# A change to a kernel

A Trainium2 kernel in Tile for eight cores. Each change is traced through the code before it is run; then its result is given, and at the end why.

## The inputs

From the reference program:

~~~python
kernel_name = 'mk_vit_tower_cls_d1_tok_img768_r4_7d6f1a'
~~~

The reference program's inputs, by name, type and shape, before any split over the cores:

~~~text
x: bfloat16 [16, 3, 96, 96]
cls_tok: bfloat16 [1, 1, 192]
L0_tok_ln_gamma: bfloat16 [3840]
L0_tok_ln_beta: bfloat16 [3840]
L0_tok_W: bfloat16 [3840, 192]
L0_tok_b: bfloat16 [192]
L0_attn_w_q: bfloat16 [192, 192]
L0_attn_b_q: bfloat16 [192]
L0_attn_w_k: bfloat16 [192, 192]
L0_attn_b_k: bfloat16 [192]
L0_attn_w_v: bfloat16 [192, 192]
L0_attn_b_v: bfloat16 [192]
L0_attn_w_o: bfloat16 [192, 192]
L0_attn_b_o: bfloat16 [192]
L0_attn_bias_table: bfloat16 [257, 12]
L0_ffn_router_w: bfloat16 [192, 8]
L0_ffn_w_gate: bfloat16 [8, 192, 192]
L0_ffn_w_up: bfloat16 [8, 192, 192]
L0_ffn_w_down: bfloat16 [8, 192, 192]
L0_ffn_ws_gate: bfloat16 [192, 768]
L0_ffn_ws_up: bfloat16 [192, 768]
L0_ffn_ws_down: bfloat16 [768, 192]
L0_ffn_sg_w: bfloat16 [192, 1]
L0_ffn_sg_b: bfloat16 [1]
~~~

## The kernel

This version passes the check below. Lines that stand in the diff are not repeated here, as marked.

~~~python
import numpy as np
import ml_dtypes
from concourse import bass, mybir
from concourse.libnrt import ArmIdentity, get_dma_mask_from_physical
BF = mybir.dt.bfloat16
F16 = mybir.dt.float16
F32 = mybir.dt.float32
AF = mybir.ActivationFunctionType
ALU = mybir.AluOpType
# ... lines 10 to 27 stand in the diff
    i2 = np.zeros((128, 37))
    for b in range(2):
        for q in range(37):
            for k in range(37):
                negblk[64 * b + q, 64 * b + k] = -1
            j2bd[64 * b + q, 64 * b + 36 - q] = 1
# ... lines 34 to 267 stand in the diff
        Bt2 = st([NT, 37], BF, "Bt2")
        V.tensor_scalar(Bt2[:], tb32[:], 1.0 / 12, None, op0=ALU.mult)
        Btbd = st([NT, NT], BF, "Btbd")
# ... lines 271 to 393 stand in the diff
        V.max(v8[:], lg[:, 0:8])
        nb = st([NT, 1], F32, "nb")
        V.tensor_scalar(nb[:], v8[:, 0:1], v8[:, 1:2], -0.5, op0=ALU.add, op1=ALU.mult)
        mk = st([NT, 8], F32, "mk")
        V.tensor_scalar(mk[:], lg[:, 0:8], v8[:, 1:2], None, op0=ALU.is_ge)
        t8 = st([NT, 8], F32, "t8")
# ... lines 400 to 473 stand in the diff
~~~

## The check

Each version is built for the chip and then run in the instruction-level simulator with its race detector on. The run must end, and the outputs must be finite and agree with the reference within bounds. A version can fail by a data race, a semaphore race, a deadlock, NaN or inf, wrong values, a read of memory that it has not written, or a refusal by the build. The simulator fills memory that was never written with NaN and refuses most reads of bytes that still belong to an earlier tile. Tile gives a tile its slot at its first write; tiles of one tag take their slots in the order in which the code first writes them, while other ready work may be reordered; a deadlock over slots is found when the kernel is built.

## Change 1, to the kernel above

~~~diff
--- before.py
+++ after.py
@@ -10,18 +10,19 @@
 AX = mybir.AxisListType
 EPS = 1e-5
 NT = 101
+SLOT = {(0, -1): 0, (0, 0): 1, (0, 1): 2, (0, 2): 3, (-1, 0): 4, (-1, 1): 5, (1, 0): 6, (1, 1): 7}
 def input_shard_spec():
     return {"x": (("core_a", "core_b", "hbm"), None, None, None)}
 def _consts():
-    tok = [64 * b + q for b in range(2) for q in range(37)]
-    parts = {}
-    parts["ident"] = np.eye(128)
-    s = np.zeros((128, 36))
+    c0 = np.zeros((36, 38))
     for b in range(2):
         for c in range(3):
             for i in range(6):
-                s[b * 18 + c * 6 + i, c * 12 + b * 6 + i] = 1
-    parts["sel36"] = s
+                p = b * 18 + c * 6 + i
+                c0[p, c * 12 + b * 6 + i] = 1
+                c0[p, 36] = i > 0
+                c0[p, 37] = i < 5
+    parts = {"ident": np.eye(128)}
     negblk = np.zeros((128, NT))
     j2bd = np.zeros((128, NT))
     j2 = np.zeros((128, 37))
@@ -34,234 +35,267 @@
             j2[64 * b + q, 36 - q] = 1
             i2[64 * b + q, q] = 1
     parts["negblk"], parts["j2bd"], parts["j2"], parts["i2"] = negblk, j2bd, j2, i2
-    hm = np.zeros((128, 6))
-    for r in range(96):
-        hm[r, r // 16] = 1
-    parts["hmask"] = hm
     up = np.zeros((128, 4))
     up[0, 1] = up[1, 2] = 1
     parts["up"] = up
-    hal = np.zeros((128, 2))
-    for p in range(36):
-        hal[p, 0] = 0.0 if p % 6 == 0 else 1.0
-        hal[p, 1] = 0.0 if p % 6 == 5 else 1.0
-    parts["halo"] = hal
-    sele = np.zeros((128, 12 * 128))
-    for n in range(1536):
-        sele[n // 192, n] = 1
+    patch = np.zeros(128)
+    for b in range(2):
+        patch[64 * b + 1 : 64 * b + 37] = 1
+    sele = np.zeros((8, 12, 128))
+    for j in range(6):
+        for c in range(2):
+            for p in range(128):
+                sele[(256 * j + 2 * p + c) // 192, 2 * j + c, p] = 1
     offs, cols, o = {}, [], 0
     for k, v in parts.items():
         offs[k] = (o, v.shape[1])
         cols.append(v)
         o += v.shape[1]
-    cb = np.concatenate(cols, axis=1).astype(ml_dtypes.bfloat16)
-    selt = np.zeros((72, NT), np.float32)
-    for b in range(2):
-        for n in range(36):
-            selt[b * 36 + n, 64 * b + 1 + n] = 1
-    patch = selt.sum(0)
-    cl = np.zeros((3, NT), np.float32)
-    cl[2] = 1 - patch
-    cc = np.zeros((NT, 2), np.float32)
-    cc[:, 0] = 1 - patch
-    cc[:, 1] = EPS * (1 - patch)
-    cf = np.zeros((128, 2 * NT + 2), np.float32)
-    cf[:72, :NT] = selt
-    cf[:3, NT : 2 * NT] = cl
-    cf[:NT, 2 * NT :] = cc
-    return cb, offs, cf, sele[:8].astype(ml_dtypes.bfloat16)
+    b16 = lambda a: a.astype(ml_dtypes.bfloat16)
+    cf = np.stack([np.where(patch > 0, EPS, 1.0), patch, 1 - patch], 1).astype(np.float32)[:NT]
+    return b16(c0), b16(np.concatenate(cols, axis=1)), offs, cf, b16(sele.reshape(8, 1536))
 def kernel(tc, ins, outs):
     nc = tc.nc
     V, S, G, T, SP = nc.vector, nc.scalar, nc.gpsimd, nc.tensor, nc.sync
-    cb_np, offs, cf_np, sele_np = _consts()
+    c0_np, cb_np, offs, cf_np, se_np = _consts()
+    c0_d = nc.inline_tensor(c0_np)
     cb_d = nc.inline_tensor(cb_np)
     cf_d = nc.inline_tensor(cf_np)
-    se_d = nc.inline_tensor(sele_np)
+    se_d = nc.inline_tensor(se_np)
     I = ins
     x = I["x"]
-    with tc.sbuf_pool(name="sb", bufs=1) as sb, tc.psum_pool(name="ps", bufs=1) as ps:
+    phys = {a.logical: a for a in (ArmIdentity(n, n=128) for n in range(128))}
+    with tc.sbuf_pool(name="sb", bufs=1) as sb, tc.psum_pool(name="ps", bufs=1) as ps, tc.manual_schedule():
         def st(shape, dt, name):
             return sb.tile(shape, dt, name=name)
         def pt(shape, bank, name, dt=F32):
             return ps.tile(shape, dt, name=name, tag=f"b{bank}")
-        X = st([36, 16, 98], BF, "X")
+        X = st([36, 1540], BF, "X")
         XH = st([36, 2, 96], BF, "XH")
         Xb = st([36, 6, 18, 16], BF, "Xb")
         Xl = st([36, 6, 16, 16], BF, "Xl")
         Xr = st([36, 6, 16, 16], BF, "Xr")
+        C0 = st([36, 38], BF, "C0")
         CB = st([128, cb_np.shape[1]], BF, "CB")
-        CF = st([128, cf_np.shape[1]], F32, "CF")
+        CF = st([NT, 3], F32, "CF")
+        I16 = st([128, 128], F16, "I16")
+        I32 = st([128, 128], F32, "I32")
         SELE = st([8, 12, 128], BF, "SELE")
         gam = st([128, 30], BF, "gam")
         bet = st([128, 30], BF, "bet")
+        gp = st([128, 30], BF, "gp")
+        gbt = st([128, 30, 4], BF, "gbt")
         W = st([128, 30, 192], BF, "W")
         Gt = st([128, 30, 128], F16, "Gt")
-        raw = st([128, 24 * 72 + 56], BF, "raw")
-        sq = st([128, 24 * 72 + 56], BF, "sq")
+        raw = st([128, 24, 128], BF, "raw")
+        Rb = st([2, 192], BF, "Rb")
         wn = {k: st([96, 2, 192], BF, "wn" + k) for k in "qkvo"}
-        wT = {k: st([96, 2, 192], BF, "wT" + k) for k in "qkvo"}
-        rows = st([1, 4, 192], BF, "rows")
-        Rb = st([2, 192], BF, "Rb")
-        gbt = st([128, 30, 4], BF, "gbt")
+        wT = {k: st([96, 2, 12, 32], BF, "wT" + k) for k in "qk"}
+        wT.update({k: st([96, 2, 192], BF, "wT" + k) for k in "vo"})
+        rowp = st([1, 2, 12, 32], BF, "rowp")
+        rowd = st([1, 2, 192], BF, "rowd")
         ones = st([1, 128], BF, "ones")
-        ones2 = st([128, 2], BF, "ones2")
+        gap = st([1, 128], BF, "gap")
+        den = st([1, 12, 17], BF, "den")
+        zz = st([128, 512], BF, "zz")
+        pw = st([128, 2], F32, "pw")
+        junk = st([1, 1], F32, "junk")
         wg = {k: st([96, 2, 1536], BF, "w" + k) for k in ("g", "u")}
         wsg = {k: st([96, 2, 768], BF, "ws" + k) for k in ("g", "u")}
-        wd = st([128, 12, 192], BF, "wd")
-        wsd = st([128, 6, 192], BF, "wsd")
-        rw = st([96, 2, 9], BF, "rw")
+        wd = st([128, 6, 2, 192], BF, "wd")
+        wsd = st([128, 3, 2, 192], BF, "wsd")
+        rw = st([96, 2, 8], BF, "rw")
+        sgw = st([96, 2], BF, "sgw")
+        rw32 = st([96, 2, 9], F32, "rw32")
         sgb = st([1, 9], BF, "sgb")
         tab = st([NT, 37, 12], BF, "tab")
+        H = st([128, 18, 128], BF, "H")
         every = st([NT, 8, 192], BF, "every")
         def C(name, p=128):
             o, n = offs[name]
             return CB[0:p, o : o + n]
-        V.memset(X[:, :, 0:1], 0.0)
-        V.memset(X[:, :, 97:98], 0.0)
+        xr = x.rearrange("b c (i p) w -> (b c i) (p w)", p=16)
+        Wr = I["L0_tok_W"].rearrange("(p k) d -> p k d", k=30)
+        row = lambda name: I[name].rearrange("(o d) -> o d", o=1)
+        half = lambda name: I[name].rearrange("(c p) d -> p c d", p=96)
+        par = lambda name: I[name].rearrange("(p c) d -> p c d", c=2)
+        pieces = [(0, 12), (12, 24), (24, 30)]
+        V.memset(zz[:], 0.0)
+        V.memset(X[:, 0:1], 0.0)
+        V.memset(X[:, 1537:1540], 0.0)
         V.memset(XH[:], 0.0)
         V.memset(ones[:], 1.0)
-        V.memset(ones2[:, 0:1], 1.0)
-        V.memset(ones2[:, 1:2], 2.0)
-        pw = st([128, 2], F32, "pw")
-        G.memset(pw[:, 0:1], -0.5)
-        G.memset(pw[:, 1:2], 0.5)
-        G.memset(gbt[:], 0.0)
-        G.memset(tab[:], 0.0)
-        G.memset(Gt[:], 0.0)
-        G.memset(sgb[:], 0.0)
-        G.memset(raw[:, 24 * 72 :], 0.0)
-        G.memset(sq[:, 24 * 72 :], 0.0)
-        xr = x.rearrange("b c (i p) w -> (b c i) p w", p=16)
-        SP.dma_start(out=X[:, :, 1:97], in_=xr)
-        S.dma_start(out=XH[1:36, 0], in_=xr[0:35, 15, :])
-        G.dma_start(out=XH[0:35, 1], in_=xr[1:36, 0, :])
-        S.dma_start(out=CB[:], in_=cb_d[:, :])
+        V.memset(gbt[:], 0.0)
+        V.memset(Gt[:].rearrange("p k (b q) -> p (k b) q", b=2)[:, :, 37:64], 0.0)
+        V.memset(Gt[:, :, 0::64], 0.0)
+        V.memset(raw[:].rearrange("p k (b q) -> p (k b) q", b=2)[:, :, 37:64], 0.0)
+        V.memset(raw[:, :, 0::64], 0.0)
+        V.memset(raw[:, :, 101:102], 1.0)
+        SP.dma_start(out=X[:, 1:1537], in_=xr)
+        S.dma_start(out=C0[:], in_=c0_d[:, :])
+        SP.dma_start(out=W[:, 0:12], in_=Wr[:, 0:12])
+        S.dma_start(out=XH[1:36, 0], in_=xr[0:35, 1440:1536])
+        S.dma_start(out=XH[0:35, 1], in_=xr[1:36, 0:96])
         S.dma_start(out=gam[:], in_=I["L0_tok_ln_gamma"].rearrange("(p k) -> p k", k=30))
         S.dma_start(out=bet[:], in_=I["L0_tok_ln_beta"].rearrange("(p k) -> p k", k=30))
-        Wr = I["L0_tok_W"].rearrange("(p k) d -> p k d", k=30)
-        for k0 in range(0, 30, 10):
-            SP.dma_start(out=W[:, k0 : k0 + 10], in_=Wr[:, k0 : k0 + 10])
+        for a, b in pieces[1:]:
+            SP.dma_start(out=W[:, a:b], in_=Wr[:, a:b])
+        G.dma_start(out=CB[:], in_=cb_d[:, :])
         G.dma_start(out=CF[:], in_=cf_d[:, :])
+        G.dma_start(out=Rb[0:1], in_=row("L0_tok_b"))
+        G.dma_start(out=Rb[1:2], in_=I["cls_tok"].rearrange("a b d -> (a b) d"))
+        G.memset(tab[:], 0.0)
+        bt = I["L0_attn_bias_table"][92:129, :]
+        for b in range(2):
+            G.dma_start(out=tab[64 * b : 64 * b + 37], in_=bass.AP(bt.tensor, bt.offset, [[12, 37], [12, 37], [1, 12]]))
         for k in "qk":
-            G.dma_start(out=wn[k][:], in_=I["L0_attn_w_" + k].rearrange("(c p) d -> p c d", p=96))
-        for n, k in enumerate("qkvo"):
-            G.dma_start(out=rows[0:1, n], in_=I["L0_attn_b_" + k].rearrange("(o d) -> o d", o=1))
-        G.dma_start(out=Rb[0:1], in_=I["L0_tok_b"].rearrange("(o d) -> o d", o=1))
-        G.dma_start(out=Rb[1:2], in_=I["cls_tok"].rearrange("a b d -> (a b) d"))
-        bt = I["L0_attn_bias_table"]
-        for b in range(2):
-            src = bt[92:129, :].copy() if False else bt[92 : 92 + 37, :]
-            src = bass.AP(src.tensor, src.offset, [[12, 37], [12, 37], [1, 12]])
-            G.dma_start(out=tab[64 * b : 64 * b + 37], in_=src)
+            SP.dma_start(out=wn[k][:], in_=half("L0_attn_w_" + k))
+        G.memset(rowp[:], 0.0)
+        for n, k in enumerate("qk"):
+            G.dma_start(out=rowp[0:1, n, :, 0:16], in_=I["L0_attn_b_" + k].rearrange("(o h d) -> o h d", o=1, d=16))
+        for n, k in enumerate("vo"):
+            G.dma_start(out=rowd[0:1, n], in_=row("L0_attn_b_" + k))
         for k in "vo":
-            SP.dma_start(out=wn[k][:], in_=I["L0_attn_w_" + k].rearrange("(c p) d -> p c d", p=96))
+            SP.dma_start(out=wn[k][:], in_=par("L0_attn_w_" + k))
+        SP.dma_start(out=rw[:], in_=par("L0_ffn_router_w"))
+        SP.dma_start(out=sgw[:], in_=I["L0_ffn_sg_w"].rearrange("(p c) e -> p (c e)", c=2))
         for k, n in (("g", "gate"), ("u", "up")):
-            SP.dma_start(out=wsg[k][:], in_=I["L0_ffn_ws_" + n].rearrange("(c p) h -> p c h", p=96))
-        SP.dma_start(out=rw[:, :, 0:8], in_=I["L0_ffn_router_w"].rearrange("(c p) e -> p c e", p=96))
-        SP.dma_start(out=rw[:, :, 8:9], in_=I["L0_ffn_sg_w"].rearrange("(c p) e -> p c e", p=96))
-        SP.dma_start(out=sgb[:, 8:9], in_=I["L0_ffn_sg_b"].rearrange("(o d) -> o d", o=1))
-        SP.dma_start(out=SELE[:], in_=se_d.rearrange("p (c m) -> p c m", m=128))
+            SP.dma_start(out=wsg[k][:], in_=par("L0_ffn_ws_" + n))
         for k, n in (("g", "gate"), ("u", "up")):
             for c in range(2):
                 SP.dma_start(
                     out=wg[k][:, c].rearrange("p (e h) -> p e h", h=192),
-                    in_=I["L0_ffn_w_" + n][:, 96 * c : 96 * c + 96].rearrange("e p h -> p e h"),
+                    in_=I["L0_ffn_w_" + n].rearrange("e (p c) h -> c p e h", c=2)[c],
                 )
-        SP.dma_start(out=wsd[:], in_=I["L0_ffn_ws_down"].rearrange("(c p) d -> p c d", p=128))
-        SP.dma_start(out=wd[:], in_=I["L0_ffn_w_down"].rearrange("e h d -> (e h) d").rearrange("(c p) d -> p c d", p=128))
-        win = lambda o: X[:, :, 1 + o : 97 + o].rearrange("p r (j q) -> p j r q", q=16)
+        SP.dma_start(out=SELE[:], in_=se_d.rearrange("p (c m) -> p c m", m=128))
+        dn = lambda a: a.rearrange("(j p c) d -> p j (c d)", p=128, c=2)
+        SP.dma_start(out=wsd[:].rearrange("p j c d -> p j (c d)"), in_=dn(I["L0_ffn_ws_down"]))
+        SP.dma_start(out=wd[:].rearrange("p j c d -> p j (c d)"), in_=dn(I["L0_ffn_w_down"].rearrange("e h d -> (e h) d")))
+        S.activation(junk[:], ones[0:1, 0:1], AF.Exp)
+        def spin(bank, n, cols=512):
+            t = pt([128, 512], bank, f"spin{bank}")
+            for _ in range(n):
+                T.matmul(t[:, 0:cols], lhsT=zz[:, 0:128], rhs=zz[:, 0:cols], start=True, stop=True)
+        spin(6, 6)
+        G.memset(pw[:, 0:1], -0.5)
+        G.memset(pw[:, 1:2], 0.5)
+        G.tensor_copy(I16[:], C("ident"))
+        G.memset(sgb[:], 0.0)
+        G.dma_start(out=sgb[:, 8:9], in_=row("L0_ffn_sg_b"))
+        for k in "qk":
+            G.memset(wT[k][:], 0.0)
+        LT = st([NT, 4], F16, "LT")
+        G.tensor_copy(LT[:, 2:3], CF[:, 2:3])
+        win = lambda o: X[:, 1 + o : 1537 + o].rearrange("p (r j q) -> p j r q", r=16, q=16)
         V.tensor_copy(Xb[:, :, 1:17], win(0))
         V.tensor_copy(Xl[:], win(-1))
+        V.memset(Xl[:, 0, :, 0:1], 0.0)
         V.tensor_copy(Xr[:], win(1))
-        for n in range(2):
-            V.tensor_scalar(Xb[:, :, 17 * n], XH[:, n].rearrange("p (j q) -> p j q", q=16), C("halo", 36)[:, n : n + 1], None, op0=ALU.mult)
-        wins = [(0, 0), (0, 1), (0, -1), (0, 2), (-1, 0), (-1, 1), (1, 0), (1, 1)]
-        Tp = [pt([128, 2, 3, 72], n, f"T{n}") for n in range(4)]
-        rawv = raw[:, 0 : 24 * 72].rearrange("p (w n) -> p w n", w=8)
-        sqv = sq[:, 0 : 24 * 72].rearrange("p (w n) -> p w n", w=8)
-        for w, (dy, off) in enumerate(wins):
-            for j in range(6):
-                if off == -1:
-                    lw = Xl[:, j].rearrange("p r q -> p (r q)")[:, 0::2]
-                elif off == 2:
-                    lw = Xr[:, j].rearrange("p r q -> p (r q)")[:, 1::2]
-                else:
-                    lw = Xb[:, j, 1 + dy : 17 + dy].rearrange("p r q -> p (r q)")[:, off::2]
-                T.matmul(
-                    Tp[w // 2][:, w % 2].rearrange("p c (bi j) -> p (c bi) j", j=6)[:, :, j],
-                    lhsT=lw,
-                    rhs=C("sel36", 36),
-                    start=True,
-                    stop=True,
-                )
-            if w % 2:
-                n = w // 2
-                S.activation(rawv[:, 2 * n : 2 * n + 2], Tp[n][:].rearrange("p w c t -> p w (c t)"), AF.Copy)
-        widx = {v: n for n, v in enumerate(wins)}
+        V.memset(Xr[:, 5, :, 15:16], 0.0)
+        for n in range(2):
+            V.tensor_scalar(Xb[:, :, 17 * n], XH[:, n].rearrange("p (j q) -> p j q", q=16), C0[:, 36 + n : 37 + n], None, op0=ALU.mult)
+        for n in range(2):
+            for s, d in ((1, 0), (0, 1), (2, 2)):
+                V.tensor_copy(gp[:, 9 * n + 3 * d : 9 * n + 3 * d + 3], gam[:, 15 * n + 3 * s : 15 * n + 3 * s + 3])
+        for s in (3, 4):
+            V.tensor_copy(
+                gp[:, 18 + 6 * (s - 3) : 24 + 6 * (s - 3)].rearrange("p (a c) -> p a c", c=3),
+                gam[:].rearrange("p (a c) -> p a c", c=15)[:, :, 3 * s : 3 * s + 3],
+            )
         V.tensor_copy(gbt[:, :, 0], gam[:])
         V.tensor_copy(gbt[:, :, 1], bet[:])
-        for p2 in range(2):
-            for s, (dy, dx) in enumerate([(0, 0), (0, -1), (0, 1), (-1, 0), (1, 0)]):
-                w = widx[(dy, p2 + dx)]
-                k = p2 * 15 + s * 3
-                V.tensor_tensor(
-                    Gt[:, k : k + 3].rearrange("p k (b q) -> p k b q", b=2)[:, :, :, 1:37],
-                    rawv[:, w].rearrange("p (c b t) -> p c b t", c=3, b=2),
-                    gam[:, k : k + 3].unsqueeze(2).unsqueeze(3).to_broadcast([128, 3, 2, 36]),
-                    op=ALU.mult,
-                )
-        for n in range(4):
-            V.tensor_tensor(sqv[:, 2 * n : 2 * n + 2], rawv[:, 2 * n : 2 * n + 2], rawv[:, 2 * n : 2 * n + 2], op=ALU.mult)
-        def wtrans(k, bank):
-            p = pt([96, 2, 192], bank, "wt" + k, BF)
-            for ci in range(2):
-                for co in range(2):
-                    T.transpose(p[:, ci, 96 * co : 96 * co + 96], wn[k][:, co, 96 * ci : 96 * ci + 96], C("ident", 96)[:, 0:96])
-            S.copy(wT[k][:], p[:])
-        wtrans("q", 6)
-        wtrans("k", 7)
-        sts = pt([128, 2], 5, "sts")
-        for which, src in ((0, raw), (1, sq)):
-            n = 0
-            for w in range(8):
-                for c in range(3):
-                    wt = 1 if w < 2 else 0
-                    o = (w * 3 + c) * 72
-                    T.matmul(sts[:, which : which + 1], lhsT=src[:, o : o + 128], rhs=ones2[:, wt : wt + 1], start=(n == 0), stop=(n == 23))
-                    n += 1
-        mv = st([72, 2], F32, "mv")
-        V.tensor_scalar(mv[:], sts[0:72], 1.0 / 3840, None, op0=ALU.mult)
-        msq = st([72, 1], F32, "msq")
-        V.tensor_tensor(msq[:], mv[:, 0:1], mv[:, 0:1], op=ALU.mult)
-        var = st([72, 1], F32, "var")
-        V.tensor_tensor(var[:], mv[:, 1:2], msq[:], op=ALU.subtract)
-        V.tensor_scalar(var[:], var[:], 0.0, EPS, op0=ALU.max, op1=ALU.add)
-        sc = st([72, 3], F32, "sc")
-        V.memset(sc[:], 0.0)
-        V.tensor_scalar(sc[:, 0:1], mv[:, 0:1], -1.0, None, op0=ALU.mult)
-        G.tensor_tensor(sc[:, 1:2], var[:], pw[0:72, 1:2], op=ALU.pow)
-        rc = st([72, 2], F32, "rc")
-        G.tensor_tensor(rc[:, 0:1], var[:], pw[0:72, 0:1], op=ALU.pow)
-        V.tensor_scalar(rc[:, 1:2], var[:], EPS, None, op0=ALU.mult)
-        selt = CF[0:72, 0:NT]
-        Lp = pt([3, NT], 6, "Lp")
-        T.matmul(Lp[:], lhsT=sc[:], rhs=selt, start=True, stop=True)
-        L = st([3, NT], F16, "L")
-        V.tensor_tensor(L[:], Lp[:], CF[0:3, NT : 2 * NT], op=ALU.add)
-        rsp = pt([NT, 2], 7, "rsp")
-        T.matmul(rsp[:], lhsT=selt, rhs=rc[:], start=True, stop=True)
-        rs = st([NT, 2], F32, "rs")
-        V.tensor_tensor(rs[:], rsp[:], CF[0:NT, 2 * NT : 2 * NT + 2], op=ALU.add)
+        Gp = pt([NT, NT + 1], 6, "Gp")
         P = pt([NT, 192], 4, "P")
         Rp = pt([3, 192], 5, "Rp")
-        T.matmul(Rp[:], lhsT=C("up", 2)[:, 0:3], rhs=Rb[:], start=True, stop=False)
-        for k0 in range(0, 30, 10):
-            for k in range(k0, k0 + 10):
-                T.matmul(Rp[:], lhsT=gbt[:, k, 0:3], rhs=W[:, k], start=False, stop=(k == 29))
-            for k in range(k0, k0 + 10):
-                T.matmul(P[:], lhsT=Gt[:, k, 0:NT], rhs=W[:, k], start=(k == 0), stop=False)
+        kk = [p2 * 15 + s * 3 + c for p2 in range(2) for s in (1, 0, 2) for c in range(3)]
+        kk += [p2 * 15 + s * 3 + c for s in (3, 4) for p2 in range(2) for c in range(3)]
+        banks = [(1, 2), (0, 3), (4, 5), (6, 7)]
+        off_of = {v: k for k, v in SLOT.items()}
+        gram = []
+        def windows(n):
+            t = pt([128, 2, 3, 72], n, f"T{n}")
+            for m, slot in enumerate(banks[n]):
+                dy, off = off_of[slot]
+                for j in range(6):
+                    if off == -1:
+                        lw = Xl[:, j].rearrange("p r q -> p (r q)")[:, 0::2]
+                    elif off == 2:
+                        lw = Xr[:, j].rearrange("p r q -> p (r q)")[:, 1::2]
+                    else:
+                        lw = Xb[:, j, 1 + dy : 17 + dy].rearrange("p r q -> p (r q)")[:, off::2]
+                    T.matmul(t[:, m].rearrange("p c (bi j) -> p (c bi) j", j=6)[:, :, j], lhsT=lw, rhs=C0[:, 0:36], start=True, stop=True)
+            a, b = banks[n]
+            for m, slot in enumerate(banks[n]):
+                S.activation(
+                    raw[:, 3 * slot : 3 * slot + 3].rearrange("p c (b q) -> p c b q", b=2)[:, :, :, 1:37],
+                    t[:, m].rearrange("p c (b n) -> p c b n", b=2),
+                    AF.Copy,
+                )
+        def stats(slot, first=False, last=False):
+            for c in range(3):
+                r = raw[:, 3 * slot + c]
+                for rep in range(2 if slot in (1, 2) else 1):
+                    T.matmul(Gp[:], lhsT=r[:, 0:NT], rhs=r[:, 0 : NT + 1], start=(first and c == 0 and rep == 0), stop=(last and c == 2))
+        def gmul(k0, slots):
+            n = 3 * slots[1] - 3 * slots[0]
+            V.tensor_tensor(
+                Gt[:, k0 : k0 + n].rearrange("p k (b q) -> p k b q", b=2)[:, :, :, 1:37],
+                raw[:, 3 * slots[0] : 3 * slots[1]].rearrange("p k (b q) -> p k b q", b=2)[:, :, :, 1:37],
+                gp[:, k0 : k0 + n].unsqueeze(2).unsqueeze(3).to_broadcast([128, n, 2, 36]),
+                op=ALU.mult,
+            )
+        def embed(a, b):
+            for n in range(a, b):
+                T.matmul(P[:], lhsT=Gt[:, n, 0:NT], rhs=W[:, kk[n]], start=(n == 0), stop=False)
+        def srows(n):
+            for k in range(*pieces[n]):
+                T.matmul(Rp[:], lhsT=gbt[:, k, 0:3], rhs=W[:, k], start=(k == 0), stop=False)
+        windows(0)
+        windows(1)
+        gmul(0, (0, 3))
+        gmul(9, (1, 4))
+        stats(1, first=True)
+        stats(2)
+        windows(2)
+        gmul(18, (4, 6))
+        windows(3)
+        gmul(24, (6, 8))
+        stats(0)
+        stats(3)
+        srows(0)
+        embed(0, 9)
+        stats(4)
+        stats(5)
+        stats(6)
+        stats(7, last=True)
+        mu = st([NT, 1], F32, "mu")
+        V.tensor_scalar(mu[:], Gp[:, NT : NT + 1], 1.0 / 3840, None, op0=ALU.mult)
+        scr = st([NT, NT], F32, "scr")
+        e2 = st([NT, 1], F32, "e2")
+        V.tensor_tensor_reduce(scr[:], Gp[:, 0:NT], C("ident", NT)[:, 0:NT], 1.0 / 3840, 0.0, ALU.mult, ALU.add, e2[:])
+        msq = st([NT, 1], F32, "msq")
+        V.tensor_tensor(msq[:], mu[:], mu[:], op=ALU.mult)
+        V.tensor_scalar(LT[:, 0:1], mu[:], -1.0, None, op0=ALU.mult)
+        var = st([NT, 1], F32, "var")
+        V.tensor_tensor(var[:], e2[:], msq[:], op=ALU.subtract)
+        V.tensor_scalar(var[:], var[:], 0.0, CF[:, 0:1], op0=ALU.max, op1=ALU.add)
+        sd = st([NT, 1], F32, "sd")
+        G.tensor_tensor(sd[:], var[:], pw[0:NT, 1:2], op=ALU.pow)
+        rs = st([NT, 2], F32, "rs")
+        G.tensor_tensor(rs[:, 0:1], var[:], pw[0:NT, 0:1], op=ALU.pow)
+        V.tensor_scalar(rs[:, 1:2], var[:], EPS, None, op0=ALU.mult)
+        V.tensor_tensor(LT[:, 1:2], sd[:], CF[:, 1:2], op=ALU.mult)
+        srows(1)
+        embed(9, 24)
+        srows(2)
+        T.matmul(Rp[:], lhsT=C("up", 2)[:, 0:3], rhs=Rb[:], start=False, stop=True)
         R = st([3, 192], F16, "R")
         S.copy(R[:], Rp[:])
+        embed(24, 30)
+        Lp = pt([3, NT], 6, "Lp", F16)
+        T.transpose(Lp[:], LT[:, 0:3], I16[0:NT, 0:NT])
+        L = st([3, NT], F16, "L")
+        V.tensor_copy(L[:], Lp[:])
         T.matmul(P[:], lhsT=L[:], rhs=R[:], start=False, stop=True)
         tb32 = st([NT, 37], F32, "tb32")
         V.tensor_reduce(tb32[:], tab[:], AX.X, ALU.add)
@@ -271,123 +305,159 @@
         G.memset(Btbd[:], 0.0)
         for b in range(2):
             G.tensor_copy(Btbd[64 * b : 64 * b + 37, 64 * b : 64 * b + 37], Bt2[64 * b : 64 * b + 37])
-        def layernorm(src, name, rstd_bias):
+        G.memset(gap[:], 0.0)
+        G.memset(gap[:, 37:64], 1.0)
+        G.memset(den[:], 0.0)
+        G.memset(den[:, :, 16:17], 1.0)
+        V16 = st([NT, 12, 17], F16, "V16")
+        G.memset(V16[:, :, 16:17], 1.0)
+        def wtrans(k, bank):
+            p = pt([96, 2, 2, 96], bank, "wt" + k, BF)
+            for ci in range(2):
+                for co in range(2):
+                    T.transpose(p[:, ci, co], wn[k][:, co, ci::2], C("ident", 96)[:, 0:96])
+            if k in "qk":
+                S.copy(wT[k][:, :, :, 0:16], p[:].rearrange("p i o (h d) -> p i (o h) d", d=16))
+            else:
+                S.copy(wT[k][:].rearrange("p i (m o) -> p i m o", o=2), p[:].rearrange("p i o m -> p i m o"))
+        wtrans("q", 0)
+        wtrans("k", 1)
+        wtrans("v", 2)
+        wtrans("o", 3)
+        def layernorm(src, name, rstd_bias, dt):
             bs = st([NT, 6], F32, name + "bs")
             V.bn_stats(bs[:], src)
             ba = st([NT, 2], F32, name + "ba")
             V.bn_aggr(ba[:], bs[:])
-            r = st([NT, 1], F32, name + "r")
             ve = st([NT, 1], F32, name + "ve")
             V.tensor_scalar(ve[:], ba[:, 1:2], rstd_bias, None, op0=ALU.add)
+            r = st([NT, 1], F32, name + "r")
             G.tensor_tensor(r[:], ve[:], pw[0:NT, 0:1], op=ALU.pow)
-            xn = st([NT, 192], BF, name + "xn")
+            xn = st([NT, 192], dt, name + "xn")
             V.tensor_scalar(xn[:], src, ba[:, 0:1], r[:], op0=ALU.subtract, op1=ALU.mult)
             return xn
-        def transp(xn, bank, name):
-            p = pt([96, 2, 128], bank, name + "p", BF)
-            for c in range(2):
-                T.transpose(p[:, c, 0:NT], xn[:, 96 * c : 96 * c + 96], C("ident", NT)[:, 0:NT])
-            o = st([96, 2, 128], F16, name)
-            V.tensor_copy(o[:, :, 0:NT], p[:, :, 0:NT])
-            return o
-        xn = layernorm(P[:], "l1", rs[:, 1:2])
-        hT = transp(xn, 7, "hT")
-        wtrans("v", 5)
-        wtrans("o", 6)
         def tk(t, c):
             return t[:, c].rearrange("p (b q) -> p b q", b=2)[:, :, 0:37]
-        qp = pt([96, 2, 74], 2, "qp")
-        kp = pt([96, 2, 74], 3, "kp")
-        for n, (p, k) in enumerate(((qp, "q"), (kp, "k"))):
-            for g in range(2):
-                T.matmul(p[:, g], lhsT=rows[0:1, n, 96 * g : 96 * g + 96], rhs=ones[0:1, 0:74], start=True, stop=False)
+        xn = layernorm(P[:], "l1", rs[:, 1:2], F16)
+        h0 = st([NT, 192], F32, "h0")
+        S.activation(h0[:], P[:], AF.Copy, scale=rs[:, 0:1])
+        qp = pt([128, 3, 74], 5, "qp")
+        kp = pt([128, 3, 74], 6, "kp")
+        for n, p in ((0, qp), (1, kp)):
+            for g in range(3):
+                T.matmul(p[:, g], lhsT=rowp[0:1, n, 4 * g : 4 * g + 4].rearrange("p h d -> p (h d)"), rhs=ones[0:1, 0:74], start=(g == 0), stop=False)
+        Sp = [pt([NT, 6, 37], n, f"Sp{n}") for n in range(2)]
+        STp = [pt([NT, 6, 37], 2 + n, f"STp{n}") for n in range(2)]
+        bc = lambda a, n=6: a.unsqueeze(1).to_broadcast([NT, n, 37])
+        for n in range(2):
+            T.matmul(Sp[n][:], lhsT=Btbd[:], rhs=bc(C("j2", NT)), start=True, stop=False)
+            T.matmul(STp[n][:], lhsT=C("j2bd", NT), rhs=bc(Bt2[:]), start=True, stop=False)
+        tp = pt([96, 2, 128], 7, "tp", F16)
+        for c in range(2):
+            T.transpose(tp[:, c, 0:NT], xn[:, c::2], I16[0:NT, 0:NT])
+        hT = st([96, 2, 128], F16, "hT")
+        V.tensor_copy(hT[:, :, 0:NT], tp[:, :, 0:NT])
+        for k, p in (("q", qp), ("k", kp)):
+            for g in range(3):
                 for c in range(2):
-                    T.matmul(p[:, g], lhsT=wT[k][:, c, 96 * g : 96 * g + 96], rhs=tk(hT, c), start=False, stop=(c == 1))
-        qT = st([96, 2, 74], F16, "qT")
+                    T.matmul(p[:, g], lhsT=wT[k][:, c, 4 * g : 4 * g + 4].rearrange("p h d -> p (h d)"), rhs=tk(hT, c), start=False, stop=(g == 2 and c == 1))
+        qT = st([128, 3, 74], F16, "qT")
+        kT = st([128, 3, 74], F16, "kT")
         S.activation(qT[:], qp[:], AF.Copy, scale=0.25)
-        Kbd = st([96, 2, 2, 6, 37], F16, "Kbd")
-        hm = C("hmask", 96).unsqueeze(1).unsqueeze(3).to_broadcast([96, 2, 6, 37])
-        for g in range(2):
-            V.tensor_tensor(
-                Kbd[:, g],
-                kp[:, g].rearrange("p (b k) -> p b k", b=2).unsqueeze(2).to_broadcast([96, 2, 6, 37]),
-                hm,
-                op=ALU.mult,
-            )
-        Sp = pt([NT, 12, 37], 0, "Sp")
-        STp = pt([NT, 12, 37], 1, "STp")
-        bc = lambda a: a.unsqueeze(1).to_broadcast([NT, 12, 37])
-        T.matmul(Sp[:], lhsT=Btbd[:], rhs=bc(C("j2", NT)), start=True, stop=False)
-        T.matmul(STp[:], lhsT=C("j2bd", NT), rhs=bc(Bt2[:]), start=True, stop=False)
-        for g in range(2):
-            for b in range(2):
-                T.matmul(
-                    Sp[64 * b : 64 * b + 37, 6 * g : 6 * g + 6],
-                    lhsT=qT[:, g, 37 * b : 37 * b + 37],
-                    rhs=Kbd[:, g, b],
-                    start=False,
-                    stop=(g == 1),
-                )
-        for g in range(2):
-            for b in range(2):
-                for h in range(6):
+        V.tensor_copy(kT[:], kp[:])
+        vp = pt([NT, 192], 7, "vp")
+        T.matmul(vp[:], lhsT=ones[0:1, 0:NT], rhs=rowd[0:1, 0], start=True, stop=False)
+        for c in range(2):
+            T.matmul(vp[:], lhsT=hT[:, c, 0:NT], rhs=wT["v"][:, c], start=False, stop=(c == 1))
+        for n in range(2):
+            for hh in range(6):
+                h = 6 * n + hh
+                g, j = h // 4, 32 * (h % 4)
+                for b in range(2):
                     T.matmul(
-                        STp[64 * b : 64 * b + 37, 6 * g + h],
-                        lhsT=Kbd[:, g, b, h],
-                        rhs=qT[:, g, 37 * b : 37 * b + 37],
+                        Sp[n][64 * b : 64 * b + 37, hh],
+                        lhsT=qT[j : j + 32, g, 37 * b : 37 * b + 37],
+                        rhs=kT[j : j + 32, g, 37 * b : 37 * b + 37],
+                        start=False,
+                        stop=(hh == 5),
+                    )
+        for n in range(2):
+            for hh in range(6):
+                h = 6 * n + hh
+                g, j = h // 4, 32 * (h % 4)
+                for b in range(2):
+                    T.matmul(
+                        STp[n][64 * b : 64 * b + 37, hh],
+                        lhsT=kT[j : j + 32, g, 37 * b : 37 * b + 37],
+                        rhs=qT[j : j + 32, g, 37 * b : 37 * b + 37],
                         start=False,
                         stop=False,
                     )
-        vp = pt([NT, 192], 5, "vp")
-        T.matmul(vp[:], lhsT=ones[0:1, 0:NT], rhs=rows[0:1, 2], start=True, stop=False)
-        for c in range(2):
-            T.matmul(vp[:], lhsT=hT[:, c, 0:NT], rhs=wT["v"][:, c], start=False, stop=(c == 1))
-        Vbd = st([NT, 12, 2, 17], F16, "Vbd")
-        G.memset(Vbd[:], 0.0)
-        for b in range(2):
-            G.memset(Vbd[64 * b : 64 * b + 37, :, b, 16:17], 1.0)
-            S.copy(Vbd[64 * b : 64 * b + 37, :, b, 0:16], vp[64 * b : 64 * b + 37].rearrange("p (h d) -> p h d", d=16))
+        S.copy(V16[:, :, 0:16], vp[:].rearrange("p (h d) -> p h d", d=16))
         mx = st([NT, 12], F32, "mx")
-        V.tensor_reduce(mx[:], Sp[:], AX.X, ALU.max)
-        D = st([NT, 12, 37], BF, "D")
-        V.tensor_tensor(D[:], bc(C("i2", NT)), mx[:].unsqueeze(2).to_broadcast([NT, 12, 37]), op=ALU.mult)
-        T.matmul(STp[:], lhsT=C("negblk", NT), rhs=D[:], start=False, stop=True)
-        PT = st([NT, 12, 37], F16, "PT")
-        S.activation(PT[:], STp[:], AF.Exp)
-        AV = pt([37, 12, 2, 17], 2, "AV")
+        D = [st([NT, 6, 37], BF, f"D{n}") for n in range(2)]
+        PT = [st([NT, 6, 37], F16, f"PT{n}") for n in range(2)]
+        for n in range(2):
+            V.tensor_reduce(mx[:, 6 * n : 6 * n + 6], Sp[n][:], AX.X, ALU.max)
+            eng = G if n == 0 else V
+            eng.tensor_tensor(D[n][:], bc(C("i2", NT)), mx[:, 6 * n : 6 * n + 6].unsqueeze(2).to_broadcast([NT, 6, 37]), op=ALU.mult)
+        for n in range(2):
+            T.matmul(STp[n][:], lhsT=C("negblk", NT), rhs=D[n][:], start=False, stop=True)
+            S.activation(PT[n][:], STp[n][:], AF.Exp)
+        S.activation(junk[:], ones[0:1, 0:1], AF.Silu)
+        AV = pt([NT, 12, 17], 5, "AV")
+        T.matmul(AV[:], lhsT=gap[0:1, 0:NT], rhs=den[:], start=True, stop=False)
         for h in range(12):
-            T.matmul(AV[:, h], lhsT=PT[:, h], rhs=Vbd[:, h], start=True, stop=True)
-        rden = st([37, 12, 2], F32, "rden")
-        V.reciprocal(rden[:], AV[:, :, :, 16])
-        ctx = st([37, 2, 192], BF, "ctx")
-        for b in range(2):
-            V.tensor_tensor(
-                ctx[:, b].rearrange("p (h d) -> p h d", d=16),
-                AV[:, :, b, 0:16],
-                rden[:, :, b].unsqueeze(2).to_broadcast([37, 12, 16]),
-                op=ALU.mult,
-            )
-        cp = pt([96, 2, 2, 64], 7, "cp", BF)
-        for c in range(2):
             for b in range(2):
-                T.transpose(cp[:, c, b, 0:37], ctx[:, b, 96 * c : 96 * c + 96], C("ident", 37)[:, 0:37])
+                r = slice(64 * b, 64 * b + 37)
+                T.matmul(AV[r, h], lhsT=PT[h // 6][r, h % 6], rhs=V16[r, h], start=False, stop=(h == 11))
+        rden = st([NT, 12], F32, "rden")
+        V.reciprocal(rden[:], AV[:, :, 16])
+        ctx = st([NT, 192], F16, "ctx")
+        V.tensor_tensor(ctx[:].rearrange("p (h d) -> p h d", d=16), AV[:, :, 0:16], rden[:].unsqueeze(2).to_broadcast([NT, 12, 16]), op=ALU.mult)
+        op = pt([NT, 192], 6, "op")
+        T.matmul(op[:], lhsT=ones[0:1, 0:NT], rhs=rowd[0:1, 1], start=True, stop=False)
+        cp = pt([96, 2, 128], 7, "cp", F16)
+        for c in range(2):
+            T.transpose(cp[:, c, 0:NT], ctx[:, c::2], I16[0:NT, 0:NT])
         cT = st([96, 2, 128], F16, "cT")
-        G.memset(cT[:], 0.0)
-        V.tensor_copy(cT[:].rearrange("p c (b q) -> p c b q", b=2)[:, :, :, 0:37], cp[:, :, :, 0:37])
-        op = pt([NT, 192], 5, "op")
-        T.matmul(op[:], lhsT=ones[0:1, 0:NT], rhs=rows[0:1, 3], start=True, stop=False)
+        V.tensor_copy(cT[:, :, 0:NT], cp[:, :, 0:NT])
         for c in range(2):
             T.matmul(op[:], lhsT=cT[:, c, 0:NT], rhs=wT["o"][:, c], start=False, stop=(c == 1))
-        h0 = st([NT, 192], F32, "h0")
-        S.activation(h0[:], P[:], AF.Copy, scale=rs[:, 0:1])
         h1 = st([NT, 192], F32, "h1")
         V.tensor_tensor(h1[:], h0[:], op[:], op=ALU.add)
-        xn2 = layernorm(h1[:], "l2", EPS)
-        h2T = transp(xn2, 7, "h2T")
-        rp = pt([NT, 9], 6, "rp")
+        G.tensor_copy(I32[:], C("ident"))
+        G.tensor_copy(rw32[:, :, 0:8], rw[:])
+        G.tensor_copy(rw32[:, :, 8], sgw[:])
+        G.memset(H[:].rearrange("p k (b q) -> p (k b) q", b=2)[:, :, 37:64], 0.0)
+        dT = st([8, 128], F16, "dT")
+        G.memset(dT[:], 0.0)
+        G.memset(every[:], 0.0)
+        xn2 = layernorm(h1[:], "l2", EPS, F32)
+        tp2 = pt([96, 2, 128], 4, "tp2")
+        for c in range(2):
+            T.transpose(tp2[:, c, 0:NT], xn2[:, c::2], I32[0:NT, 0:NT])
+        h2T = st([96, 2, 128], F16, "h2T")
+        V.tensor_copy(h2T[:, :, 0:NT], tp2[:, :, 0:NT])
+        h2f = st([96, 2, 128], F32, "h2f")
+        S.copy(h2f[:, :, 0:NT], tp2[:, :, 0:NT])
+        up = {}
+        def proj(grp, bg, bu):
+            up[grp] = [pt([128, 6, 74], bg, f"g{grp}"), pt([128, 6, 74], bu, f"u{grp}")]
+            for p, k in zip(up[grp], ("g", "u")):
+                src = wsg[k] if grp == 0 else wg[k]
+                for ch in range(6):
+                    o = (0 if grp == 0 else 768 * (grp - 1)) + 256 * (ch // 2) + ch % 2
+                    for c in range(2):
+                        T.matmul(p[:, ch], lhsT=src[:, c, o : o + 255 : 2], rhs=tk(h2T, c), start=(c == 0), stop=(c == 1))
+        sg = [st([128, 6, 74], BF, f"sg{n}") for n in range(3)]
+        su = [st([128, 6, 74], BF, f"su{n}") for n in range(3)]
+        proj(0, 0, 1)
+        rp = pt([NT, 9], 7, "rp")
         T.matmul(rp[:], lhsT=ones[0:1, 0:NT], rhs=sgb[:], start=True, stop=False)
         for c in range(2):
-            T.matmul(rp[:], lhsT=h2T[:, c, 0:NT], rhs=rw[:, c], start=False, stop=(c == 1))
+            T.matmul(rp[:], lhsT=h2f[:, c, 0:NT], rhs=rw32[:, c], start=False, stop=(c == 1))
+        S.activation(sg[0][:], up[0][0][:], AF.Silu)
         lg = st([NT, 9], F32, "lg")
         V.tensor_copy(lg[:], rp[:])
         v8 = st([NT, 8], F32, "v8")
@@ -400,74 +470,60 @@
         S.activation(t8[:], lg[:, 0:8], AF.Tanh, bias=nb[:])
         ta = st([NT, 1], F32, "ta")
         S.activation(ta[:], lg[:, 8:9], AF.Tanh, scale=0.5)
+        Hv = lambda n: H[:, 6 * n : 6 * n + 6].rearrange("p c (b q) -> p (c b) q", b=2)[:, :, 0:37]
+        v3 = lambda t: t[:].rearrange("p c (b q) -> p (c b) q", b=2)
+        V.tensor_tensor(Hv(0), v3(sg[0]), v3(up[0][1]), op=ALU.mult)
         al = st([NT, 2], F32, "al")
-        V.tensor_scalar(al[:, 0:1], ta[:], 0.5, 0.5, op0=ALU.mult, op1=ALU.add)
         V.tensor_scalar(al[:, 1:2], ta[:], -0.25, 0.25, op0=ALU.mult, op1=ALU.add)
         dg1 = st([NT, 8], F32, "dg1")
         V.scalar_tensor_tensor(dg1[:], t8[:], 1.0, mk[:], op0=ALU.add, op1=ALU.mult)
-        dg = st([NT, 8], BF, "dg")
+        dg = st([NT, 8], F16, "dg")
         V.tensor_scalar(dg[:], dg1[:], al[:, 1:2], None, op0=ALU.mult)
-        dp = pt([8, NT], 7, "dp", BF)
-        T.transpose(dp[:], dg[:], C("ident", NT)[:, 0:NT])
-        dT = st([8, 128], BF, "dT")
-        V.memset(dT[:], 0.0)
+        V.tensor_scalar(al[:, 0:1], ta[:], 0.5, 0.5, op0=ALU.mult, op1=ALU.add)
+        proj(1, 2, 3)
+        S.activation(sg[1][:], up[1][0][:], AF.Silu)
+        dp = pt([8, NT], 4, "dp", F16)
+        T.transpose(dp[:], dg[:], I16[0:NT, 0:NT])
         V.tensor_copy(dT[:, 0:NT], dp[:])
-        H = st([128, 18, 128], BF, "H")
-        G.memset(H[:], 0.0)
-        o1 = None
-        acc = [pt([NT, 192], 4, "o1"), pt([NT, 192], 7, "o2")]
-        banks = [(0, 1), (2, 3), (0, 1)]
-        for grp in range(3):
-            gp = pt([128, 6, 74], banks[grp][0], f"g{grp}")
-            up = pt([128, 6, 74], banks[grp][1], f"u{grp}")
-            for p, k in ((gp, "g"), (up, "u")):
-                src = wsg[k] if grp == 0 else wg[k]
-                base = 0 if grp == 0 else 768 * (grp - 1)
-                for ch in range(6):
-                    for c in range(2):
-                        o = base + ch * 128
-                        T.matmul(p[:, ch], lhsT=src[:, c, o : o + 128], rhs=tk(h2T, c), start=(c == 0), stop=(c == 1))
-            sg = st([128, 6, 74], BF, f"sg{grp}")
-            S.activation(sg[:], gp[:], AF.Silu)
-            Hv = H[:, 6 * grp : 6 * grp + 6].rearrange("p c (b q) -> p (c b) q", b=2)[:, :, 0:37]
-            v3 = lambda t: t[:].rearrange("p c (b q) -> p (c b) q", b=2)
-            if grp:
-                gb = pt([128, 6, 74], 4 + grp, f"gb{grp}")
-                for ch in range(6):
-                    T.matmul(gb[:, ch], lhsT=SELE[:, 6 * (grp - 1) + ch], rhs=dT[:].rearrange("p (b q) -> p b q", b=2)[:, :, 0:37], start=True, stop=True)
-                su = st([128, 6, 74], BF, f"su{grp}")
-                V.tensor_tensor(su[:], sg[:], up[:], op=ALU.mult)
-                V.tensor_tensor(Hv, v3(su), v3(gb), op=ALU.mult)
-            else:
-                V.tensor_tensor(Hv, v3(sg), v3(up), op=ALU.mult)
+        proj(2, 5, 6)
+        S.activation(sg[2][:], up[2][0][:], AF.Silu)
+        gb = []
+        for grp, bank in ((1, 7), (2, 4)):
+            g = pt([128, 6, 74], bank, f"gb{grp}")
+            gb.append(g)
+            for ch in range(6):
+                T.matmul(g[:, ch], lhsT=SELE[:, 6 * (grp - 1) + ch], rhs=dT[:].rearrange("p (b q) -> p b q", b=2)[:, :, 0:37], start=True, stop=True)
+        o1 = pt([NT, 192], 0, "o1")
         for ch in range(6):
-            T.matmul(acc[0][:], lhsT=H[:, ch, 0:NT], rhs=wsd[:, ch], start=(ch == 0), stop=(ch == 5))
+            T.matmul(o1[:], lhsT=H[:, ch, 0:NT], rhs=wsd[:, ch // 2, ch % 2], start=(ch == 0), stop=(ch == 5))
+        o2 = pt([NT, 192], 1, "o2")
         t1 = st([NT, 192], F32, "t1")
-        V.scalar_tensor_tensor(t1[:], acc[0][:], al[:, 0:1], h1[:], op0=ALU.mult, op1=ALU.add)
-        for ch in range(12):
-            T.matmul(acc[1][:], lhsT=H[:, 6 + ch, 0:NT], rhs=wd[:, ch], start=(ch == 0), stop=(ch == 11))
         mine = st([NT, 192], BF, "mine")
-        V.tensor_tensor(mine[:], t1[:], acc[1][:], op=ALU.add)
-        phys = {a.logical: a for a in (ArmIdentity(n, n=128) for n in range(128))}
-        G.memset(every[:], 0.0)
+        V.tensor_tensor(su[1][:], sg[1][:], up[1][1][:], op=ALU.mult)
+        V.tensor_tensor(Hv(1), v3(su[1]), v3(gb[0]), op=ALU.mult)
+        for ch in range(6):
+            T.matmul(o2[:], lhsT=H[:, 6 + ch, 0:NT], rhs=wd[:, ch // 2, ch % 2], start=(ch == 0), stop=False)
+        V.tensor_tensor(su[2][:], sg[2][:], up[2][1][:], op=ALU.mult)
+        V.tensor_tensor(Hv(2), v3(su[2]), v3(gb[1]), op=ALU.mult)
+        V.scalar_tensor_tensor(t1[:], o1[:], al[:, 0:1], h1[:], op0=ALU.mult, op1=ALU.add)
+        for ch in range(6, 12):
+            T.matmul(o2[:], lhsT=H[:, 6 + ch, 0:NT], rhs=wd[:, ch // 2, ch % 2], start=False, stop=(ch == 11))
+        V.tensor_tensor(mine[:], t1[:], o2[:], op=ALU.add)
         ov = outs[0].rearrange("(r b) q d -> b q r d", b=2)
+        SP.dma_start(out=ov[0][:, 0], in_=mine[0:37])
+        S.dma_start(out=ov[1][:, 0], in_=mine[64:NT])
         with tc.collective(replica_groups=[list(range(8))], shared_outs=[every[:]], sems=2) as cc:
-            (recv, sent) = cc.sems
+            recv, sent = cc.sems
             for arm in tc.SwitchCoreId([mybir.EngineType.Pool], n=128):
                 r = arm.logical % 8
                 base = arm.logical - r
                 dst = phys[base].pa
+                to = lambda k: get_dma_mask_from_physical(phys[base + k].pa.phys, dst.phys)
                 if r:
-                    mask = get_dma_mask_from_physical(arm.pa.phys, dst.phys)
-                    cc.remote_dma(every[:, r], mine[:], remote_sem=recv, pid=dst.pnc, routing_id=dst.rid, dma_engine_mask=mask, local_sem=sent)
-                    cc.wait_inc(sent, bin(mask).count("1"), acquire=[every[:]], acquire_for_writing=[mine[:]])
+                    cc.remote_dma(every[:, r], mine[:], remote_sem=recv, pid=dst.pnc, routing_id=dst.rid, dma_engine_mask=to(r), local_sem=sent)
+                    cc.wait_inc(sent, bin(to(r)).count("1"), acquire=[every[:]], acquire_for_writing=[mine[:]])
                 else:
-                    tot = sum(
-                        bin(get_dma_mask_from_physical(phys[base + k].pa.phys, dst.phys)).count("1")
-                        for k in range(1, 8)
-                    )
                     cc.wait_entry_barrier(synchronizes=[every[:]])
-                    cc.wait_inc(recv, tot, acquire=[every[:]])
-        for b, eng in ((0, SP), (1, S)):
-            eng.dma_start(out=ov[b][:, 0], in_=mine[64 * b : 64 * b + 37])
-            eng.dma_start(out=ov[b][:, 1:8], in_=every[64 * b : 64 * b + 37, 1:8])
+                    cc.wait_inc(recv, sum(bin(to(k)).count("1") for k in range(1, 8)), acquire=[every[:]])
+        SP.dma_start(out=ov[0][:, 1:8], in_=every[0:37, 1:8])
+        S.dma_start(out=ov[1][:, 1:8], in_=every[64:NT, 1:8])
~~~

### Trace

1. The diff in order.
   - `_consts`: new `c0` [36,38], `patch`, re-indexed `sele`, and `cf` [NT,3]. `tc.manual_schedule()` is added. `X` becomes flat [36,1540].
   - New tiles: `I16`, `I32`, `gp`, `rowp`, `rowd`, `gap`, `den`, `zz`, `junk`, `rw32`. `wT` for q and k is padded to 32 per head.
   - Loads: q and k use `half`; v, o, router and `wsg` weights use `par` (row 2p+c). `spin(6, 6)` writes bank 6.
   - Patch embedding: windows in banks 0-3, Gram `Gp` in 6, `P` in 4, `Rp` in 5, `Lp` in 6.
   - Attention: `qp` 5, `kp` 6, `Sp` 0-1, `STp` 2-3, `vp` 7, `AV` 5, `op` 6, `cp` 7. `Kbd` and `Vbd` are gone.
   - FFN: `proj` in banks 0/1, 2/3, 5/6; `rp` 7, `dp` 4, `gb` 7 and 4, `o1` 0, `o2` 1. Then early output DMAs of `mine` and the collective.

2. Window edges. `win(-1)` reads X[0:1536] and `win(1)` reads X[2:1538]. The DMA fills 1..1536, and memsets fill 0 and 1537..1539. Row wrap-around is cut by `V.memset(Xl[:, 0, :, 0:1], 0.0)` and `V.memset(Xr[:, 5, :, 15:16], 0.0)`, both after their copies. `XH` is zeroed before its DMAs. All bytes are written.

3. `raw` and `Gp`. The memsets cover columns 37..63, 101..127, 0 and 64, then column 101 becomes 1. The activation fills 1..36 and 65..100. Slots 1 and 2 are summed twice, giving 6 + 4 = 10 window counts of 3x128, which is 3840. `Gp[:, 101]` is the sum, and its diagonal is the sum of squares. Gap and class rows get variance max(0,0)+1 through `CF[:,0:1]`, so pow meets no zero. One `start` opens Gp, at slot 1, c=0, rep=0.

4. Gamma order. `gmul(0,(0,3))` uses slots 0,1,2, which are offsets -1,0,1 and hence s=1,0,2. `gmul(9,(1,4))` uses offsets 0,1,2. `kk` lists s in (1,0,2), then s=3 and 4 with p2 inside. `gp` is filled in the same order, so embed multiplies the matching W rows. `Rp` opens at k=0 and closes with `up`; `P` opens at n=0 and closes with L times R.

5. Slots. Does a later tile in a bank precede an old tile's last reader in program order?
   - Bank 4: `P` is last read by `h0`, before `tp2`; `tp2` is read before `dp`, and `dp` before `gb2`.
   - Bank 7: `tp`, `vp`, `cp`, `rp`, `gb1` are each read before the next.
   - Bank 0: T0, wtq, Sp0, g0 (Silu read), o1. Bank 1: u0 is read by Hv(0) before o2.
   - Banks 5 and 6: Rp/qp/AV/g2 and Gp/Lp/kp/op/u2 keep the same order.

   No cycle appears.

6. Projections. `wT` for q and k is zeroed by GpSimd before `S.copy(wT[k][:, :, :, 0:16], ...)`; o*6+h names the head. Input features are 2p+ci, matching `xn[:, c::2]`. For v and o the output index is 2m+o, matching `par`. In `qp`, only g=0 has `start`; it clears the bank's bits, and g=1,2 find clear bits and overwrite, as the Trainium skill's PSUM page describes. These close.

7. FFN indices. For group 2, ch=5: o = 768+512+1 = 1281, and the slice 1281:1536:2 has 128 elements. Hidden unit 256j+2p+c agrees with `wd` and `SELE`. H's gap columns are cleared, and `dT` is cleared before its partial copy. `rw32` columns 0-7 and 8 are written before `rp`. Bias and router operands are each pairwise one dtype.

8. Denominator. `gap` times `den` puts 1 at column 16 of rows 37..63 in AV, so `V.reciprocal(rden[:], AV[:, :, 16])` has no zero there. The opening matmul has M=101 and covers all four quadrants. Rows 0..36 and 64..100 gain softmax sums from V16's ones column.

9. Scores. The old code contracted 96 partitions against a masked Kbd. The new lines are `lhsT=qT[j : j + 32, g, ...]` and `rhs=kT[j : j + 32, g, ...]` with output `Sp[n][64 * b : 64 * b + 37, hh]`. Trips for n=0:
   - hh=0: j=0, rows 0-31, outputs at partitions 0 and 64.
   - hh=1: j=32, same two output ranges.
   - hh=3: j=96.
   - hh=5: g=1, j=32.

   For n=1, hh=0: h=6, j=64. Four row tiles thus write one bank; each write is 37 columns wide, in quadrants 0-1 or 2-3.

10. Is anything ordering hh=0,b=0 (row tile 0) against hh=1,b=0 (row tile 32)? They write quadrants 0-1 of bank 0 at columns 0-36 and 37-73. Only the b=1 matmul lies between, in row tile 0 and column tile 64. The Trainium skill's PSUM page says different row tiles cannot access one PSUM bank at the same time, that software must order them, and that two such writes to one bank and quadrant raise the collision error at four or more fp32 columns. The TensorE page says matmuls in distinct row groups run concurrently, starting about 4 ns apart. Tile gives two TensorE instructions queue order only and adds no wait across row tiles. No other engine's instruction sits between these matmuls to force one. The suspicion stays open: this is an unordered pair in one bank.

11. The same holds for `STp[n]`, whose operands are also sliced `j : j + 32`. AV uses row tiles 0 and 64, but their outputs are in quadrants 0-1 and 2-3, so the measured bank-and-quadrant rule keeps them apart. The column tiles differ with b in the score loops too, but that separates only b=0 from b=1, not successive heads.

12. Collective. `to(r)` takes the mask from phys[base+r], which is the arm itself; `tot` is the same sum. `every` is zeroed on GpSimd beforehand. The early DMAs only read `mine`, as does the remote DMA. Output regions 0 and 1:8 are disjoint. This closes.

13. Weighing. Arithmetic, initialization and slots close. The remaining fault is steps 9-10: adjacent 32-row tiles writing the same bank and quadrants, with nothing ordering them on any schedule. The forecast is a PSUM bank conflict, with some doubt whether the check models concurrency between row tiles.

Verdict before the run: it fails with a data race (chance of passing: 42 in 100).

### Result

The version failed with a data race.

~~~text
concourse.bass_interp.WorkerRaceCondition: Worker process crashed during simulation: 1 (exit code 1), 2 (exit code 1), 3 (exit code 1), 4 (exit code 1), 5 (exit code 1), 6 (exit code 1), 7 (exit code 1), 8 (exit code 1)
Worker 1 raised bass_rust.PsumBankConflict: PSUM bank conflict (core 0): PE WRITE(Sp0_475) and the earlier PE WRITE(Sp0_475) both use PSUM bank 3, partitions 0-31, and nothing orders them: the earlier instruction is PE instruction #382 and engine PE is only synchronized with PE instructions through #374. PSUM collision: two Tensor Engine matmuls from different row tiles (stationary operands at SBUF partitions 0 and 32, tiling mode 32x64) write the same PSUM bank quadrant (partitions 0-36 and 0-36) without ordering. The PE array runs different row tiles of one tiling mode concurrently; on trn2  [cut]
Prior Instruction I-508 :  PE Matmult wait:S[DVE_88]>=49 out=[dt.float32@Sp0_475_set:[[222, 37], [1, 37]]] in=[dt.float16@kT_501_set:[[222, 32], [1, 37]], dt.float16@qT_500_set:[[222, 32], [1, 37]]] start_tensor_calc=False stop_tensor_calc=False tile_size=(32, 64) tile_position=(0, 0) ldweights=False  layer=timed_kernel
Current Instruction I-510 :  PE Matmult out=[dt.float32@Sp0_475_set+37:[[222, 37], [1, 37]]] in=[dt.float16@kT_501_set+7104:[[222, 32], [1, 37]], dt.float16@qT_500_set+7104:[[222, 32], [1, 37]]] start_tensor_calc=False stop_tensor_calc=False tile_size=(32, 64) tile_position=(32, 0) ldweights=False  layer=timed_kernel
Prior Instruction Traceback:
File "kernel.py", line 377, in kernel
T.matmul(
Current Instruction Traceback:
File "kernel.py", line 377, in kernel
T.matmul(
(The other
~~~

## Why change 1 failed

Another version passed the same check. Against the failing version (the hunks that bear on the fault; 3 others are left out):

~~~diff
--- before.py
+++ after.py
@@ -346,12 +346,10 @@
         for n, p in ((0, qp), (1, kp)):
             for g in range(3):
                 T.matmul(p[:, g], lhsT=rowp[0:1, n, 4 * g : 4 * g + 4].rearrange("p h d -> p (h d)"), rhs=ones[0:1, 0:74], start=(g == 0), stop=False)
-        Sp = [pt([NT, 6, 37], n, f"Sp{n}") for n in range(2)]
-        STp = [pt([NT, 6, 37], 2 + n, f"STp{n}") for n in range(2)]
-        bc = lambda a, n=6: a.unsqueeze(1).to_broadcast([NT, n, 37])
-        for n in range(2):
-            T.matmul(Sp[n][:], lhsT=Btbd[:], rhs=bc(C("j2", NT)), start=True, stop=False)
-            T.matmul(STp[n][:], lhsT=C("j2bd", NT), rhs=bc(Bt2[:]), start=True, stop=False)
+        Sp = [pt([NT, 3, 37], j, f"Sp{j}") for j in range(4)]
+        bc = lambda a, n=3: a.unsqueeze(1).to_broadcast([NT, n, 37])
+        for j in range(4):
+            T.matmul(Sp[j][:], lhsT=Btbd[:], rhs=bc(C("j2", NT)), start=True, stop=False)
         tp = pt([96, 2, 128], 7, "tp", F16)
         for c in range(2):
             T.transpose(tp[:, c, 0:NT], xn[:, c::2], I16[0:NT, 0:NT])
@@ -369,55 +367,52 @@
         T.matmul(vp[:], lhsT=ones[0:1, 0:NT], rhs=rowd[0:1, 0], start=True, stop=False)
         for c in range(2):
             T.matmul(vp[:], lhsT=hT[:, c, 0:NT], rhs=wT["v"][:, c], start=False, stop=(c == 1))
-        for n in range(2):
-            for hh in range(6):
-                h = 6 * n + hh
-                g, j = h // 4, 32 * (h % 4)
-                for b in range(2):
-                    T.matmul(
-                        Sp[n][64 * b : 64 * b + 37, hh],
-                        lhsT=qT[j : j + 32, g, 37 * b : 37 * b + 37],
-                        rhs=kT[j : j + 32, g, 37 * b : 37 * b + 37],
-                        start=False,
-                        stop=(hh == 5),
-                    )
-        for n in range(2):
-            for hh in range(6):
-                h = 6 * n + hh
-                g, j = h // 4, 32 * (h % 4)
-                for b in range(2):
-                    T.matmul(
-                        STp[n][64 * b : 64 * b + 37, hh],
-                        lhsT=kT[j : j + 32, g, 37 * b : 37 * b + 37],
-                        rhs=qT[j : j + 32, g, 37 * b : 37 * b + 37],
-                        start=False,
-                        stop=False,
-                    )
+        def scores(out, lhs, rhs, g, j, stop):
+            for b in range(2):
+                T.matmul(
+                    out[j][64 * b : 64 * b + 37, g],
+                    lhsT=lhs[32 * j : 32 * j + 32, g, 37 * b : 37 * b + 37],
+                    rhs=rhs[32 * j : 32 * j + 32, g, 37 * b : 37 * b + 37],
+                    start=False,
+                    stop=stop,
+                )
+        for g in range(3):
+            for j in range(4):
+                scores(Sp, qT, kT, g, j, g == 2)
         S.copy(V16[:, :, 0:16], vp[:].rearrange("p (h d) -> p h d", d=16))
-        mx = st([NT, 12], F32, "mx")
-        D = [st([NT, 6, 37], BF, f"D{n}") for n in range(2)]
-        PT = [st([NT, 6, 37], F16, f"PT{n}") for n in range(2)]
-        for n in range(2):
-            V.tensor_reduce(mx[:, 6 * n : 6 * n + 6], Sp[n][:], AX.X, ALU.max)
-            eng = G if n == 0 else V
-            eng.tensor_tensor(D[n][:], bc(C("i2", NT)), mx[:, 6 * n : 6 * n + 6].unsqueeze(2).to_broadcast([NT, 6, 37]), op=ALU.mult)
-        for n in range(2):
-            T.matmul(STp[n][:], lhsT=C("negblk", NT), rhs=D[n][:], start=False, stop=True)
-            S.activation(PT[n][:], STp[n][:], AF.Exp)
+        STp = [pt([NT, 3, 37], 4 + j, f"STp{j}") for j in range(4)]
+        for j in range(4):
+            T.matmul(STp[j][:], lhsT=C("j2bd", NT), rhs=bc(Bt2[:]), start=True, stop=False)
+        for g in range(3):
+            for j in range(4):
+                scores(STp, kT, qT, g, j, False)
+        mx = st([NT, 4, 3], F32, "mx")
+        D = st([NT, 4, 3, 37], BF, "D")
+        PT = st([NT, 4, 3, 37], F16, "PT")
+        dmul = lambda eng, j: eng.tensor_tensor(D[:, j], bc(C("i2", NT)), mx[:, j].unsqueeze(2).to_broadcast([NT, 3, 37]), op=ALU.mult)
+        for j in range(4):
+            V.tensor_reduce(mx[:, j], Sp[j][:], AX.X, ALU.max)
+        for j in (0, 1):
+            dmul(G, j)
+        for j in (2, 3):
+            dmul(V, j)
+        for j in (0, 2, 1, 3):
+            T.matmul(STp[j][:], lhsT=C("negblk", NT), rhs=D[:, j], start=False, stop=True)
+            S.activation(PT[:, j], STp[j][:], AF.Exp)
         S.activation(junk[:], ones[0:1, 0:1], AF.Silu)
-        AV = pt([NT, 12, 17], 5, "AV")
+        AV = pt([NT, 12, 17], 0, "AV")
         T.matmul(AV[:], lhsT=gap[0:1, 0:NT], rhs=den[:], start=True, stop=False)
         for h in range(12):
             for b in range(2):
                 r = slice(64 * b, 64 * b + 37)
-                T.matmul(AV[r, h], lhsT=PT[h // 6][r, h % 6], rhs=V16[r, h], start=False, stop=(h == 11))
+                T.matmul(AV[r, h], lhsT=PT[r, h % 4, h // 4], rhs=V16[r, h], start=False, stop=(h == 11))
         rden = st([NT, 12], F32, "rden")
         V.reciprocal(rden[:], AV[:, :, 16])
         ctx = st([NT, 192], F16, "ctx")
         V.tensor_tensor(ctx[:].rearrange("p (h d) -> p h d", d=16), AV[:, :, 0:16], rden[:].unsqueeze(2).to_broadcast([NT, 12, 16]), op=ALU.mult)
-        op = pt([NT, 192], 6, "op")
+        op = pt([NT, 192], 1, "op")
         T.matmul(op[:], lhsT=ones[0:1, 0:NT], rhs=rowd[0:1, 1], start=True, stop=False)
-        cp = pt([96, 2, 128], 7, "cp", F16)
+        cp = pt([96, 2, 128], 2, "cp", F16)
         for c in range(2):
             T.transpose(cp[:, c, 0:NT], ctx[:, c::2], I16[0:NT, 0:NT])
         cT = st([96, 2, 128], F16, "cT")
~~~

The loops over `hh` take their operands from `qT[j : j + 32, ...]` and `kT[j : j + 32, ...]` with `j = 32 * (h % 4)`, and all six heads write one tile, `Sp[n]`. I-508 sits at tile_position (0, 0) and I-510 at (32, 0). Both write partitions 0-36 of that tile, at column offsets 0 and 37: head 0 and head 1 for b=0. Nothing waits between them; the message has PE synchronized with its own instructions only through #374, while the earlier write is #382.

The deciding rule stands on the skill's PSUM page and in the message: different row tiles of one tiling mode must not write one bank and quadrant at the same time, and software must order them. Queue order does not do so, since row tiles of one tiling mode run concurrently.

The repair gives each row tile its own PSUM tile: `Sp` becomes four tiles indexed by `j`, `scores` writes `out[j]` from rows `32 * j : 32 * j + 32`, and `STp` likewise takes four tiles, under the tags `b4` to `b7`. Successive score writes to one tile then come from one row tile. That cures the collision rather than silencing the check.

A chip would be harmed: the PSUM page measured error 1004 for such TensorE pairs at four or more fp32 columns, and these write 37. This kernel on a chip: not run.

The trace in hindsight. Step 10 decided it, naming the very pair of the message: head 0 and head 1, b=0, columns 0-36 and 37-73. The result settles the doubt in step 13 whether the check models concurrent row tiles.

Step 10 is false in "bank 0": the message says PSUM bank 3, since `b0` is only a pool tag.

Steps 1 and 5 use tag numbers as bank numbers in the same way, but the argument over slots needs only the tags. Step 9 is true: the six heads of one `Sp[n]` come from four row tiles and write one bank, 37 columns each, in quadrants 0-1 or 2-3.

Step 11's second fault, `STp`, is removed in the passing version by its four tiles. Its remark on AV stands: the passing kernel keeps row slices at 0 and 64 in one tile, with outputs in different quadrants.

To carry over. When a change slices matmul operands at different 32-partition starts, check that matmuls from different row tiles of one tiling mode do not write the same PSUM bank and quadrant unless something orders them; TensorE queue order does not.
